# A change to a kernel

A Trainium2 kernel in raw Bass. Each change is traced through the code before it is run; then its result is given, and at the end why.

## The inputs

The reference program's inputs, by name, type and shape:

~~~text
x: float32 [3125, 128]
src: int32 [100000]
dst: int32 [100000]
edge_attr_64: float32 [100000, 64]
edge_weight: float32 [100000]
node_vec: float32 [3125]
L0_gnn_W_fc: float32 [8, 128, 16]
L0_gnn_a_l: float32 [8, 16]
L0_gnn_a_r: float32 [8, 16]
L0_gnn_ln_gamma: float32 [128]
L0_gnn_ln_beta: float32 [128]
L0_gnn_W1: float32 [128, 512]
L0_gnn_b1: float32 [512]
L0_gnn_W2: float32 [512, 128]
L0_gnn_b2: float32 [128]
L1_gnn_Wt: float32 [1, 64]
L1_gnn_bt: float32 [64]
L1_gnn_Wq1: float32 [128, 128]
L1_gnn_bq1: float32 [128]
L1_gnn_Wk1: float32 [128, 128]
L1_gnn_bk1: float32 [128]
L1_gnn_Wv1: float32 [128, 128]
L1_gnn_bv1: float32 [128]
L1_gnn_We1: float32 [128, 128]
L1_gnn_Wskip1: float32 [128, 128]
L1_gnn_bskip1: float32 [128]
L1_gnn_Wq2: float32 [128, 128]
L1_gnn_bq2: float32 [128]
L1_gnn_Wk2: float32 [128, 128]
L1_gnn_bk2: float32 [128]
L1_gnn_Wv2: float32 [128, 128]
L1_gnn_bv2: float32 [128]
L1_gnn_We2: float32 [128, 128]
L1_gnn_Wskip2: float32 [128, 128]
L1_gnn_bskip2: float32 [128]
L2_gnn_Wq: float32 [128, 128]
L2_gnn_bq: float32 [128]
L2_gnn_Wk: float32 [128, 128]
L2_gnn_bk: float32 [128]
L2_gnn_Wv: float32 [128, 128]
L2_gnn_bv: float32 [128]
L2_gnn_Wr: float32 [128, 128]
L2_gnn_br: float32 [128]
L3_gnn_Wl1: float32 [128, 128]
L3_gnn_Wr1: float32 [128, 128]
L3_gnn_att1: float32 [8, 16]
L3_gnn_b1: float32 [128]
L3_gnn_g1: float32 [128]
L3_gnn_be1: float32 [128]
L3_gnn_Wl2: float32 [128, 128]
L3_gnn_Wr2: float32 [128, 128]
L3_gnn_att2: float32 [8, 16]
L3_gnn_b2: float32 [128]
L3_gnn_g2: float32 [128]
L3_gnn_be2: float32 [128]
~~~

## The kernel

This version passes the check below. Parts that the changes do not touch are left out, as marked.

~~~python
from contextlib import ExitStack
import numpy as np
import concourse.bass as bass
from concourse import mybir
F32 = mybir.dt.float32
I32 = mybir.dt.int32
BF16 = mybir.dt.bfloat16
ALU = mybir.AluOpType
ACT = mybir.ActivationFunctionType
AX = mybir.AxisListType
P = 128
D = 128
G = 8
HALF = G // 2
# ... lines 15 to 22 left out
TWO_PI_LOW = float(2 * np.pi - 6.28125)
def bc(ap, shape):
    return ap.to_broadcast(shape)
class Plan:
    def __init__(self, nc, ctx, x, src, edge_attr):
# ... lines 28 to 37 left out
        def sb(name, shape, dt=F32):
            return ctx.enter_context(nc.sbuf_tensor(name, shape, dt))
# ... lines 40 to 42 left out
        self.banks = [ctx.enter_context(nc.psum_tensor(f"bank{b}", [P, 512], F32)) for b in range(8)]
        self.ident = sb("ident", [P, P])
        self.ident_b = sb("ident_b", [P, P], BF16)
        self.head8, self.head4 = sb("head8", [P, D]), sb("head4", [P, D])
        self.iota_free, self.iota_free_i = sb("iota_free", [P, P]), sb("iota_free_i", [P, P], I32)
        self.node_id_i = sb("node_id_i", [P, NB], I32)
        self.half_pi = sb("half_pi", [P, 1])
        self.eps = sb("eps", [P, 1])
        self.one = sb("one", [P, 1])
# ... lines 52 to 77 left out
def wait(eng, sem, value):
    if isinstance(value, int) and value <= 0:
        return
    eng.wait_ge(sem, value)
def settle(eng, passed):
    eng.sem_inc(passed, 1)
class Stage:
# ... lines 85 to 109 left out
    def tensor(self, ctx, name, shape, dt=F32):
        return ctx.enter_context(self.nc.sbuf_tensor(self.name(name), shape, dt))
# ... lines 112 to 120 left out
def setup_graph(nc, pl, sems, x, src, dst, edge_weight, node_vec):
    sem = Stage(nc, sems)
# ... lines 123 to 128 left out
    with ExitStack() as ctx:
        def sb(name, shape, dt=F32):
            return sem.tensor(ctx, name, shape, dt)
# ... lines 132 to 142 left out
        neg = sb("neg", [P, TB, 2 * P])
# ... lines 144 to 181 left out
        before = sb("before", [P, NB])
# ... lines 183 to 188 left out
        tables, marks, rows = sem("tables_stored"), sem("marks_stored"), sem("rows_stored")
# ... lines 190 to 203 left out
        with nc.Block() as block:
            @block.sync
            def _(sp):
# ... lines 207 to 241 left out
                sp.dma_start(pl.neg_tab.rearrange("(g p) w -> p g w", p=P), neg[:, :, :]).then_inc(marks, 16)
                sp.wait_ge(rows_copied, 1)
                sp.dma_start(pl.row_tab.rearrange("(k p) -> k p", p=P), tile_rows_t[:, :]).then_inc(rows, 16)
                sp.wait_ge(rows, 16)
# ... lines 246 to 281 left out
            def _(act):
                act.wait_ge(made, 16)
                act.activation(node_row, node_row_i, ACT.Copy).then_inc(node_row_ready, 1)
            @block.vector
            def _(v):
# ... lines 287 to 317 left out
                v.tensor_reduce(n_starts[:, :], start[:, :, :], AX.X, ALU.add).then_inc(starts_ready, 1)
# ... lines 319 to 361 left out
                for half, (lo, hi) in enumerate(halves):
# ... lines 363 to 365 left out
                    link(v.tensor_reduce(cnt[:, h], hit[:, h, :], AX.X, ALU.add))
                    link(v.tensor_scalar(pe_pos[:, h], cnt[:, h], -1.0, None, ALU.add))
                    link(v.tensor_tensor(hit[:, h, :], bc(pl.iota_free[:, :].unsqueeze(1), [P, n, P]),
                                         bc(pe_pos[:, h].unsqueeze(2), [P, n, P]), ALU.is_equal))
                    link(v.tensor_tensor(hit[:, h, :], hit[:, h, :], found[:, h, P:2 * P], ALU.mult))
                    link(v.tensor_reduce(lr_sel[:, h], hit[:, h, :], AX.X, ALU.add))
# ... lines 372 to 391 left out
                link(v.tensor_tensor(compact[:, :], compact[:, :], bc(n_run[:, NB - 1:NB], [P, NB]), ALU.add))
# ... lines 393 to 397 left out
            def _(pe):
                sem.clear_last(pe)
                def shift(bank, vals, n, done):
                    pe.matmul(ps[bank][:, 0:n], shift_m[:, :], vals[:, 0:n], start=True, stop=True)
                    pe.matmul(ps[bank][:, 64:64 + n - 1], corner_m[:, :], vals[:, 0:n - 1], start=True, stop=True
                              ).then_inc(done, 1)
                def prefix(bank, vals, n, done):
                    pe.matmul(ps[bank][:, 0:n], below_m[:, :], vals[:, 0:n], start=True, stop=True)
                    pe.matmul(ps[bank][:, 64:64 + n], ones_m[:, :], vals[:, 0:n], start=True, stop=True
                              ).then_inc(done, 1)
# ... lines 408 to 422 left out
                pe.transpose(ps[3][0:2 * TB, 0:P], tile_rows[:, :], pl.ident[:, :]).then_inc(rows_turned, 1)
                pe.wait_ge(dl_ready, 1)
                for n, tiles in enumerate((src_f, dl[:, :, P:2 * P], last_in_tile, weight)):
                    for half in range(2):
                        wait(pe, turned_used, 2 * n + half - 1)
                        lo, hi = (0, 4) if half == 0 else (4, TB)
                        for g in range(lo, hi):
                            ins = pe.transpose(ps[4 + half][:, (g - lo) * P:(g - lo + 1) * P], tiles[:, g, :],
                                               pl.ident[:, :])
# ... lines 432 to 437 left out
def edge_sweep(nc, pl, sems, kind, H, tab, q_tab, part_tab, last_rows, scale, w):
    sem = Stage(nc, sems)
    TW = tab.shape[1]
    QW = q_tab.shape[1]
    C = D // H
    R = G * H
    W = D + 2 * H
    NG = pl.NG
    QB = 1 if kind == "gat" else 2
    PAIR = 2
    NPAIR = G // PAIR
    S = SLOTS
    act_builds = kind in ("tconv", "gatv2")
    with ExitStack() as ctx:
        def sb(name, shape, dt=F32):
            return sem.tensor(ctx, name, shape, dt)
        rows = [sb(f"rows{u}", [P, G, TW]) for u in range(S)]
        qwin = [sb(f"qwin{u}", [P, G, QW]) for u in range(S)]
# ... lines 456 to 473 stand in the diff
            rel = sb("rel", [P, G])
            attr = [sb(f"attr{u}", [P, G, D]) for u in range(S)]
            ang, turns = sb("ang", [P, G, 64]), sb("turns", [P, G, 64])
# ... lines 477 to 487 stand in the diff
        last_got, passes = sem.lasting("last_gathered")
        done_blocks = (NG - 1) // (P // G)
        q_loaded = [sem(f"q_loaded{u}") for u in range(S)]
        neg_loaded = [sem(f"neg_loaded{u}") for u in range(S)]
        part_stored = [sem(f"part_stored{u}") for u in range(S)]
# ... lines 493 to 496 left out
        hot_copied = sem("hot_copied")
        hot_cast = sem("hot_cast")
        q_done = sem("q_done")
        q_used = sem("q_used")
        alpha_done = sem("alpha_done")
        alpha_turned = sem("alpha_turned")
# ... lines 503 to 526 stand in the diff
            for i, k, u in ring[:FIRST]:
                body(i, k, u, i)
            with eng.Fori(2, LAST // S) as j:
                for u in range(S):
                    body(j * S + u, j, u, FIRST + u)
            for i, k, u in ring[LAST:]:
                body(i, k, u, i)
        def near(i, k, u, n, d):
            return i + d, k + (u + d) // S, (u + d) % S, n + d
        def has(n, d=0):
            return 0 <= n + d < NG
        with nc.Block() as block:
            @block.sync
            def _(sp):
                window = [sp.alloc_register(sem.name(f"window{t}")) for t in range(G)]
                def load(i, k, u, n):
                    if n >= S:
                        wait(sp, q_done, (i - S + 1) * QB)
# ... lines 545 to 550 left out
                    marks = pl.neg_tab[bass.ds(i * G, G), :].unsqueeze(1)
                    sp.dma_start(neg[u][:, :], bc(marks, [G, H, 2 * P])).then_inc(neg_loaded[u], 16)
                    if kind == "tconv":
                        sp.dma_start(attr_t[u][:, :], pl.attr_tab[bass.ds(i * P, P), :]).then_inc(attr_loaded[u], 16)
                def load_messages(i, k, u, n):
                    if n >= S:
                        wait(sp, attr_turned, 2 * (i - S + 1))
                    if n < NG - 1:
                        src_ap = pl.edge_attr[bass.ds(i * (G * P), G * P), :].rearrange("(t p) c -> p t c", p=P)
                        sp.dma_start(attr[u][:, :, 64:D], src_ap).then_inc(attr_loaded[u], 16)
# ... lines 561 to 564 left out
                    if full:
                        sp.dma_start(attr[u][:, 0:full, 64:D],
                                     pl.edge_attr[base:base + full * P, :].rearrange("(t p) c -> p t c", p=P)
                                     ).then_inc(attr_loaded[u], 16)
                    if pl.E > base + full * P:
                        sp.dma_start(attr[u][0:pl.E - base - full * P, full, 64:D],
                                     pl.edge_attr[base + full * P:pl.E, :]).then_inc(attr_loaded[u], 16)
                def store_parts(i, k, u, n):
                    wait(sp, part_copied, (i + 1) * NPAIR)
                    out = part_tab[bass.ds(i * (G * P), G * P), :].rearrange("(t p) w -> p t w", p=P)
                    sp.dma_start(out, part[u][:, :, :]).then_inc(part_stored[u], 16)
                def store_attr(i, k, u, n):
                    wait(sp, attr_copied, 2 * (i + 1))
                    sp.dma_start(pl.attr_tab[bass.ds(i * P, P), :], attr_t[u % 2][:, :]).then_inc(attr_stored[u % 2], 16)
                def body(*g):
                    n = g[3]
                    if has(n, 2):
                        load(*near(*g, 2))
                    if kind == "gat" and has(n):
                        load_messages(*g)
                    if kind == "gat" and has(n, -3):
                        store_attr(*near(*g, -3))
                    if has(n, -2):
                        store_parts(*near(*g, -2))
# ... lines 589 to 594 left out
                if kind == "gat":
# ... lines 596 to 598 left out
            def _(pool):
                def gather(i, k, u, n):
                    if n >= S:
                        wait(pool, msg_done, 3 * (i - S + 1))
                    wait(pool, idx_ready, i + 1)
                    settle(pool, pool_passed)
                    for t in range(G):
                        pool.indirect_dma_start(out=rows[u][:, t, :], out_offset=None, in_=tab,
                                                in_offset=bass.IndirectOffsetOnAxis(ap=idx[u][:, t:t + 1], axis=0)
                                                ).then_inc(gathered[u], 16)
                def body(*g):
                    if has(g[3], 2):
                        gather(*near(*g, 2))
# ... lines 612 to 617 left out
            @block.scalar
            def _(act):
                def indices(i, k, u, n):
                    if n >= S:
                        wait(act, gathered[u], 16 * G * k)
# ... lines 623 to 633 stand in the diff
                        wait(act, part_done, NPAIR * (i - S + 1))
                    act.activation(hot[u][:, :, :], hot_b[u % 2][:, :, :], ACT.Copy).then_inc(hot_cast, 1)
                def measure(i, k, u, n, half):
                    if n >= 1:
                        wait(act, hot_built, i)
                    for t in range(half * HALF, (half + 1) * HALF):
                        ins = act.activation(gap[:, t, :], pl.iota_free[:, :], ACT.Abs, scale=-1.0,
                                             bias=pl.rank_col[:, bass.ds(i * G + t, 1)])
                    if half:
                        ins.then_inc(gap_done, 1)
                def build_hot(i, k, u, n):
                    wait(act, gap_done, i + 1)
                    if n >= 2:
                        wait(act, hot_turned, i - 1)
                        wait(act, hot_cast, i - 1)
                    act.activation(hot_b[u % 2][:, :, :], gap[:, :, :], ACT.Relu, scale=-1.0, bias=pl.one[:, 0:1]
                                   ).then_inc(hot_built, 1)
                def exps(i, k, u, n):
                    wait(act, diff_done, i + 1)
# ... lines 653 to 663 stand in the diff
                    wait(act, part_done, NPAIR * i + c + 1)
# ... lines 665 to 683 stand in the diff
                        exps(*near(*g, -1))
                    if act_builds and has(n, 2):
# ... lines 686 to 702 stand in the diff
                        build_hot(*near(*g, 2))
# ... lines 704 to 709 stand in the diff
                indices(0, 0, 0, 0)
                indices(1, 0, 1, 1)
                indices(2, 0, 2, 2)
                if act_builds:
                    for i in range(2):
                        for half in range(2):
# ... lines 716 to 723 stand in the diff
                sem.clear_last(pe)
                def turn_hot(i, k, u, n):
# ... lines 726 to 735 stand in the diff
                    wait(pe, q_loaded[u], 16 * G * (k + 1))
                    if kind == "tconv":
                        wait(pe, attr_loaded[u], 16 * (k + 1))
                    per = G // QB
                    for h in range(QB):
                        if n >= 1:
                            wait(pe, q_used, QB * (i - 1) + h + 1)
                        if kind == "tconv":
                            if n >= 1:
                                wait(pe, e_used, 2 * (i - 1) + h + 1)
                            for t in range(h * per, (h + 1) * per):
                                pe.matmul(e_ps[h][:, (t - h * per) * D:(t - h * per + 1) * D],
                                          attr_t[u][:, t * P:(t + 1) * P], w["We"][:, :], start=True, stop=True)
                        for t in range(h * per, (h + 1) * per):
                            ins = pe.matmul(q_ps[h][:, (t - h * per) * QW:(t - h * per + 1) * QW], hot_t[:, t, :],
                                            qwin[u][:, t, :], start=True, stop=True)
                        ins.then_inc(q_done, 1)
                def turn_probs(i, k, u, n):
                    wait(pe, exp_done, i + 1)
                    settle(pe, pe_passed)
                    pe.transpose(max_ps, seg_max[:, :], pl.ident[0:R, 0:R])
                    pe.transpose(prob_ps, prob[:, :], pl.ident[0:R, 0:R]).then_inc(prob_turned, 1)
# ... lines 758 to 792 stand in the diff
                        turn_hot(*near(*g, 1))
                    if has(n, -2):
# ... lines 795 to 806 stand in the diff
                        spread(*near(*g, 1))
                turn_hot(0, 0, 0, 0)
                spread(0, 0, 0, 0)
                bodies(pe, body)
# ... lines 811 to 830 stand in the diff
                    v.tensor_tensor_scan(seg_max[:, ::-1], neg[u][:, 2 * P - 1:P - 1:-1], fwd[:, ::-1], 0.0,
                                         ALU.add, ALU.max).then_inc(max_done, 1)
                    wait(v, max_done, i + 1)
# ... lines 834 to 925 stand in the diff
                bodies(v, body)
        sem.close()
    return last_got, passes, done_blocks
def gather_last(pool, pl, part_tab, last_rows, got, first, end):
    for g in range(first, end):
        pool.indirect_dma_start(out=last_rows[:, g, :], out_offset=None, in_=part_tab[0:min(end * P, pl.TT) * P, :],
                                in_offset=bass.IndirectOffsetOnAxis(ap=pl.tile_last_i[:, g:g + 1], axis=0)
                                ).then_inc(got, 16)
def node_stage(nc, pl, sems, merge=None, after=None, vectors=(), norm_input=False, proj=None, pieces=(), out=None,
               ffn=None):
    sem = Stage(nc, sems)
# ... lines 937 to 940 left out
    most = max(hi - lo for lo, hi in chunks)
    ps = pl.banks
    HALVES = ((0, 4), (4, TB))
    if merge:
        H, scale, last_rows, (last_got, merges, done_blocks) = merge
        W = D + 2 * H
        C = D // H
        head = pl.head8 if H == 8 else pl.head4
        part_tab = pl.part_tab[H]
    if proj:
        weights, biases, dest, gat = proj
        n_out = len(weights)
        n_cols = sum(d in ("k", "v", "xl", "z") for d in dest)
        TW = D + 16 if gat else D * n_cols
        table = pl.gat_tab if gat else (pl.kv_tab if n_cols == 2 else pl.xl_tab)
        q_tab = pl.er_tab if gat else pl.q_tab
    with ExitStack() as ctx:
        def sb(name, shape, dt=F32):
            return sem.tensor(ctx, name, shape, dt)
        if merge:
# ... lines 961 to 964 left out
            first = sb("first", [P, TB, W])
# ... lines 966 to 970 left out
            own = sb("own", [P, NB, W])
            share, weight = sb("share", [P, NB, H]), sb("weight", [P, NB, H])
            att = pl.hn if after == "ffn" else own[:, :, 0:D]
# ... lines 974 to 999 left out
        rows = [sb(f"row{n}", [P, D]) for n in range(len(vectors))]
# ... lines 1001 to 1003 left out
        if proj:
            wcat = sb("wcat", [P, n_out * D])
            bias = sb("bias", [P, n_out * D])
            ht = [sb(f"ht{u}", [P, P]) for u in range(2)]
            q_rows = sb("q_rows", [P, NB, 8 if gat else D])
            t_rows = sb("t_rows", [P, NB, TW])
            if gat:
                a_l, a_r, prod = sb("a_l", [P, D]), sb("a_r", [P, D]), sb("prod", [P, most, D])
# ... lines 1012 to 1039 left out
        with nc.Block() as block:
            @block.sync
            def _(sp):
                for t, a in zip(rows, vectors):
                    sp.dma_start(t[:, :], a.partition_broadcast(P)).then_inc(vectors_loaded, 16)
                if proj:
# ... lines 1046 to 1051 left out
                    for n, b in enumerate(biases):
                        if b is not None:
                            sp.dma_start(bias[:, n * D:(n + 1) * D], b.partition_broadcast(P)).then_inc(loaded, 16)
# ... lines 1055 to 1068 left out
                if merge:
                    def move_firsts(cols, done, load):
                        def move(tile, rows):
                            dst, src = (tile, rows) if load else (rows, tile)
                            sp.dma_start(dst, src).then_inc(done, 16)
# ... lines 1074 to 1127 left out
            def _(pe):
# ... lines 1129 to 1158 left out
                if proj:
# ... lines 1160 to 1162 left out
                    def turn(b):
                        pe.wait_ge(block_ready, b + 1)
                        wait(pe, turned_copied, b - 1)
                        pe.transpose(in_ps[b % 2][:, 0:P], x_in[:, b, :], pl.ident[:, :]).then_inc(turned, 1)
# ... lines 1167 to 1176 left out
                def ffn_turn(b):
                    wait(pe, ffn_copied, b - 1)
                    pe.transpose(ps[b % 2][:, 0:P], pl.hn[:, b, :], pl.ident[:, :]).then_inc(ffn_turned, 1)
# ... lines 1180 to 1214 left out
            def _(act):
                def tiles():
# ... lines 1217 to 1224 left out
                    act.activation(keep_e[:, :], keep[:, :], ACT.Exp, scale=scale).then_inc(exps_ready, 1)
                    act.activation(take_e[:, :], take[:, :], ACT.Exp, scale=scale).then_inc(exps_ready, 1)
                    act.wait_ge(join_args, 1)
                    act.activation(f_own[:, :, :], d_own[:, :, :], ACT.Exp, scale=scale).then_inc(join_exps, 1)
                    act.activation(f_run[:, :, :], d_run[:, :, :], ACT.Exp, scale=scale).then_inc(join_exps, 1)
                norms = [0]
                def roots(c):
# ... lines 1232 to 1234 left out
                    act.activation(std[:, lo:hi], moments[:, lo:hi, 1], ACT.Sqrt, bias=pl.eps[:, 0:1]).then_inc(std_ready, 1)
# ... lines 1236 to 1239 left out
                def ffn_copy(b):
                    act.wait_ge(ffn_turned, b + 1)
                    wait(act, hidden_done, b - 1)
                    act.activation(ffn_t[b % 2][:, :], ps[b % 2][:, 0:P], ACT.Copy).then_inc(ffn_copied, 1)
                def ffn_relu(b):
                    act.wait_ge(hidden_done, b + 1)
                    wait(act, ffn_done, b - 1)
                    for k in range(PARTS):
                        ins = act.activation(hidden[b % 2][:, k, :], hidden_ps[b % 2][:, k * P:(k + 1) * P], ACT.Relu,
                                             bias=b1_col[:, k:k + 1])
# ... lines 1250 to 1259 left out
                def inputs(c):
                    act.wait_ge(input_ready, c + 1)
                    def put(b):
                        if norm_input:
                            act.activation(x_in[:, b, :], pl.x_sb[:, b, :], ACT.Relu, scale=rstd[:, b:b + 1],
                                           bias=shift[:, b:b + 1]).then_inc(block_ready, 1)
                        elif after == "norm":
                            act.activation(x_in[:, b, :], att[:, b, :], ACT.Identity, scale=rstd[:, b:b + 1],
                                           bias=shift[:, b:b + 1]).then_inc(block_ready, 1)
# ... lines 1269 to 1272 left out
                    for b in range(lo, hi):
# ... lines 1274 to 1277 left out
                        act.activation(ht[b % 2][:, :], in_ps[b % 2][:, 0:P], ACT.Copy).then_inc(turned_copied, 1)
# ... lines 1279 to 1297 left out
            def _(v):
# ... lines 1299 to 1363 left out
                def use(c):
# ... lines 1365 to 1386 left out
                    flat = "p b d -> p (b d)"
# ... lines 1388 to 1427 left out
                if after == "norm":
                    v.wait_ge(cols_loaded, 32)
                    v.tensor_copy(beta_wide[:, :], bc(beta_col[:, :], [P, P])).then_inc(beta_ready, 1)
# ... lines 1431 to 1469 left out
def gnn_kernel(nc, a, out):
    sems = {"sets": ([], []), "left": [], "lasting": {}, "stages": 0}
    with ExitStack() as ctx:
        pl = Plan(nc, ctx, a["x"], a["src"], a["edge_attr_64"])
        def tile(c, name, shape):
            return c.enter_context(nc.sbuf_tensor(name, shape, F32))
        last_flat = tile(ctx, "last_rows", [P, pl.TB * (D + 16)])
        last_rows = {H: last_flat[:, 0:pl.TB * (D + 2 * H)].rearrange("p (g w) -> p g w", w=D + 2 * H) for H in (8, 4)}
        def sweep(kind, H, tab, q_tab, scale, w):
            return H, scale, last_rows[H], edge_sweep(nc, pl, sems, kind, H, tab, q_tab, pl.part_tab[H], last_rows[H], scale, w)
# ... lines 1480 to 1501 left out
        node_stage(nc, pl, sems, merge=parts, after="stream", norm_input=True,
                   proj=([w["Wq"], w["Wk"], w["Wv"], w["Wr"]], [w["bq"], w["bk"], w["bv"], w["br"]],
                         ["q", "k", "v", "res"], None))
# ... lines 1505 to 1509 left out
                v = tile(c, "att" + n, [P, D])
# ... lines 1511 to 1517 left out
        node_stage(nc, pl, sems, merge=parts, after="norm_stream", vectors=post("2"), out=out)
# ... lines 1519 to 1532 left out
~~~

## The check

Each version is built for the chip and then run in the instruction-level simulator with its race detector on. The run must end, and the outputs must be finite and agree with the reference within bounds. A version can fail by a data race, a semaphore race, a deadlock, NaN or inf, wrong values, a read of memory that it has not written, or a refusal by the build. The simulator fills memory that was never written with NaN and refuses most reads of bytes that still belong to an earlier tile.

## Change 1, to the kernel above

~~~diff
--- before.py
+++ after.py
@@ -456,18 +456,15 @@
         neg = [sb(f"neg{u}", [R, 2 * P]) for u in range(S)]
         idx = [sb(f"idx{u}", [P, G], I32) for u in range(S)]
         hot = [sb(f"hot{u}", [P, G, P]) for u in range(S)]
-        if kind != "gat":
-            hot_b = [sb(f"hot_b{u}", [P, G, P], BF16) for u in range(2)]
+        hot_b = [sb(f"hot_b{u}", [P, G, P], BF16) for u in range(2)]
         if act_builds:
             gap = sb("gap", [P, G, P], BF16)
         hot_t = sb("hot_t", [P, G, P])
         alpha = sb("alpha", [P, G, H])
-        fwd = sb("fwd", [R, P])
         seg_max = sb("seg_max", [R, P])
         diff = sb("diff", [R, P])
         prob = sb("prob", [R, P])
-        pm = sb("pm", [P, 2 * R])
-        msg = sb("msg", [P, G, W])
+        msg = [sb(f"msg{u}", [P, G, W]) for u in range(2)]
         part = [sb(f"part{u}", [P, G, W]) for u in range(S)]
         prod = [sb(f"prod{h}", [P, HALF, D]) for h in range(2)]
         if kind == "gat":
@@ -477,11 +474,16 @@
             ang2 = [sb(f"ang2{u}", [P, G, 64]) for u in range(S)]
         if kind in ("gat", "tconv"):
             attr_t = [sb(f"attr_t{u}", [P, G * P]) for u in range(2 if kind == "gat" else S)]
-        hot_ps = [pl.banks[0], pl.banks[2]] if kind == "gat" else [pl.banks[0][:, :].bitcast(BF16)]
+        hot_ps = pl.banks[0][:, :].bitcast(BF16)
         q_ps = [pl.banks[1], pl.banks[2]]
         e_ps = [pl.banks[3], pl.banks[4]]
+        if kind == "gat":
+            ang_ps, turn_ps = pl.banks[2], pl.banks[3]
+        const = pl.banks[4]
+        iota_ps, Wt_ps, bt_ps, att_ps = const[:, 0:P], const[:, P:P + 64], const[:, P + 64:2 * P], const[:, P:2 * P]
         small = pl.banks[5]
         alpha_t = small[0:R, 0:P]
+        fwd = small[0:R, 3 * P:4 * P]
         prob_ps, max_ps = small[:, P:P + R], small[:, P + R:P + 2 * R]
         part_ps = [pl.banks[6], pl.banks[7]]
         gathered = [sem.indirect(f"gathered{u}") for u in range(S)]
@@ -503,24 +505,27 @@
         fwd_done, max_done, diff_done = sem("fwd_done"), sem("max_done"), sem("diff_done")
         exp_done = sem("exp_done")
         prob_turned = sem("prob_turned")
-        prob_copied = sem("prob_copied")
+        const_ready = sem("const_ready")
         msg_done = sem("msg_done")
         part_done = sem("part_done")
         part_copied = sem("part_copied")
         pool_passed, pe_passed = sem("pool_passed"), sem("pe_passed")
         step = sem("score_step")
-        STEPS = {"gat": 7, "gatv2": 4}.get(kind, 0)
+        STEPS = {"gat": 6, "gatv2": 2}.get(kind, 0)
         if kind in ("gat", "tconv"):
             attr_loaded = [sem(f"attr_loaded{u}") for u in range(S)]
         if kind == "gat":
             attr_stored = [sem(f"attr_stored{u}") for u in range(2)]
             angle_done = sem("angle_done")
+            folded = sem("folded")
             cos_done = sem("cos_done")
             attr_turned = sem("attr_turned")
             attr_copied = sem("attr_copied")
             tail_zeroed = sem("tail_zeroed")
         if kind == "tconv":
             e_used = sem("e_used")
+        if kind == "gatv2":
+            added, slope_done = sem("added"), sem("slope_done")
         ring = [(i, i // S, i % S) for i in range(NG + 3)]
         FIRST, LAST = 2 * S, (NG - 3) // S * S
         def bodies(eng, body):
@@ -623,11 +628,8 @@
                     act.activation(idx[u][:, :], pl.src_col[:, bass.ds(i * G, G)], ACT.Copy).then_inc(idx_ready, 1)
                 def copy_hot(i, k, u, n):
                     wait(act, hot_turned, i + 1)
-                    per = G // len(hot_ps)
-                    for h, bank in enumerate(hot_ps):
-                        ins = act.activation(hot_t[:, h * per:(h + 1) * per, :],
-                                             bank[:, 0:per * P].rearrange("p (t e) -> p t e", t=per), ACT.Copy)
-                    ins.then_inc(hot_copied, 1)
+                    act.activation(hot_t[:, :, :], hot_ps[:, 0:G * P].rearrange("p (t e) -> p t e", t=G), ACT.Copy
+                                   ).then_inc(hot_copied, 1)
                 def cast_hot(i, k, u, n):
                     wait(act, hot_built, i + 1)
                     if n >= S:
@@ -653,11 +655,11 @@
                     if n >= 1:
                         wait(act, prob_turned, i)
                     act.activation(prob[:, :], diff[:, :], ACT.Exp, scale=scale).then_inc(exp_done, 1)
-                def copy_probs(i, k, u, n):
-                    wait(act, prob_turned, i + 1)
-                    if n >= 1:
-                        wait(act, msg_done, 3 * i)
-                    act.activation(pm[:, :], small[:, P:P + 2 * R], ACT.Copy).then_inc(prob_copied, 1)
+                def slopes(i, k, u, n):
+                    for h in range(2):
+                        wait(act, added, 2 * i + h + 1)
+                        act.activation(prod[h][:, :, :].rearrange("p t d -> p (t d)"), q_ps[h][:, :], ACT.Copy, scale=0.2
+                                       ).then_inc(slope_done, 1)
                 def copy_parts(i, k, u, n, c):
                     if n >= S and c == 0:
                         wait(act, part_stored[u], 16 * k)
@@ -665,19 +667,21 @@
                     act.activation(part[u][:, PAIR * c:PAIR * (c + 1), :],
                                    part_ps[c % 2][:, 0:PAIR * W].rearrange("p (t w) -> p t w", t=PAIR), ACT.Copy
                                    ).then_inc(part_copied, 1)
+                def folds(i, k, u, n):
+                    wait(act, angle_done, i + 1)
+                    act.activation(ang2[u][:, :, :], ang2[u][:, :, :], ACT.Abs).then_inc(folded, 1)
                 def cosines(i, k, u, n):
-                    wait(act, angle_done, i + 1)
+                    wait(act, folded, i + 1)
                     if n >= S:
                         wait(act, attr_turned, 2 * (i - S + 1))
-                    act.activation(attr[u][:, :, 0:64], ang2[u][:, :, :], ACT.Sin, bias=pl.half_pi[:, 0:1]
+                    act.activation(attr[u][:, :, 0:64], ang2[u][:, :, :], ACT.Sin, scale=-1.0, bias=pl.half_pi[:, 0:1]
                                    ).then_inc(cos_done, 1)
-                def copy_attr(i, k, u, n):
-                    if n >= 2:
+                def copy_attr(i, k, u, n, h):
+                    if n >= 2 and h == 0:
                         wait(act, attr_stored[u % 2], 16 * (2 * k + u // 2))
-                    for h in range(2):
-                        wait(act, attr_turned, 2 * i + h + 1)
-                        act.activation(attr_t[u % 2][:, h * HALF * P:(h + 1) * HALF * P], e_ps[h][:, :], ACT.Copy
-                                       ).then_inc(attr_copied, 1)
+                    wait(act, attr_turned, 2 * i + h + 1)
+                    act.activation(attr_t[u % 2][:, h * HALF * P:(h + 1) * HALF * P], turn_ps[:, :], ACT.Copy
+                                   ).then_inc(attr_copied, 1)
                 def body(*g):
                     u, n = g[2:]
                     if has(n, -1):
@@ -686,17 +690,19 @@
                         measure(*near(*g, 2), 0)
                     if has(n, 1):
                         copy_hot(*near(*g, 1))
+                    if kind == "gatv2" and has(n):
+                        slopes(*g)
                     if has(n, -2):
                         copy_parts(*near(*g, -2), 0)
                         copy_parts(*near(*g, -2), 1)
-                    if has(n, -1):
-                        copy_probs(*near(*g, -1))
+                    if kind == "gat" and has(n, -3):
+                        copy_attr(*near(*g, -3), 0)
                     if has(n, -2):
                         for c in range(2, NPAIR):
                             copy_parts(*near(*g, -2), c)
                     if kind == "gat" and has(n, -3):
-                        copy_attr(*near(*g, -3))
-                    if kind != "gat" and has(n, 1):
+                        copy_attr(*near(*g, -3), 1)
+                    if has(n, 1):
                         cast_hot(*near(*g, 1))
                     if act_builds and has(n, 2):
                         measure(*near(*g, 2), 1)
@@ -704,6 +710,9 @@
                     if has(n, 3):
                         indices(*near(*g, 3))
                     if kind == "gat" and u % 2 == 0:
+                        for d in (-2, -1):
+                            if has(n, d):
+                                folds(*near(*g, d))
                         for d in (-2, -1):
                             if has(n, d):
                                 cosines(*near(*g, d))
@@ -716,8 +725,7 @@
                             measure(i, 0, i, i, half)
                         build_hot(i, 0, i, i)
                 copy_hot(0, 0, 0, 0)
-                if kind != "gat":
-                    cast_hot(0, 0, 0, 0)
+                cast_hot(0, 0, 0, 0)
                 bodies(act, body)
             @block.tensor
             def _(pe):
@@ -726,10 +734,8 @@
                     wait(pe, hot_built, i + 1)
                     if n >= 1:
                         wait(pe, hot_copied, i)
-                    per = G // len(hot_ps)
-                    one_hot, ident = (hot[u], pl.ident) if kind == "gat" else (hot_b[u % 2], pl.ident_b)
                     for t in range(G):
-                        ins = pe.transpose(hot_ps[t // per][:, t % per * P:(t % per + 1) * P], one_hot[:, t, :], ident[:, :])
+                        ins = pe.transpose(hot_ps[:, t * P:(t + 1) * P], hot_b[u % 2][:, t, :], pl.ident_b[:, :])
                     ins.then_inc(hot_turned, 1)
                 def spread(i, k, u, n):
                     wait(pe, hot_copied, i + 1)
@@ -758,35 +764,32 @@
                 def turn_alpha(i, k, u, n):
                     wait(pe, alpha_done, QB * (i + 1))
                     if n >= 1:
-                        wait(pe, prob_copied, i)
+                        wait(pe, msg_done, 3 * i)
                     settle(pe, pe_passed)
                     pe.transpose(alpha_t, alpha[:, :, :].rearrange("p t h -> p (t h)"), pl.ident[:, :]
                                  ).then_inc(alpha_turned, 1)
                 def sum_parts(i, k, u, n, c):
                     if c == 0:
-                        if kind != "gat":
-                            wait(pe, hot_cast, i + 1)
+                        wait(pe, hot_cast, i + 1)
                         wait(pe, msg_done, 3 * (i + 1))
                     if n >= 1 or c >= 2:
                         wait(pe, part_copied, NPAIR * i + c - 1)
                     for t in range(PAIR):
                         ins = pe.matmul(part_ps[c % 2][:, t * W:(t + 1) * W], hot[u][:, PAIR * c + t, :],
-                                        msg[:, PAIR * c + t, :], start=True, stop=True)
+                                        msg[u % 2][:, PAIR * c + t, :], start=True, stop=True)
                     ins.then_inc(part_done, 1)
-                def turn_attr(i, k, u, n):
+                def turn_attr(i, k, u, n, h):
                     wait(pe, cos_done, i + 1)
                     if n < NG - 1:
                         wait(pe, attr_loaded[u], 16 * (k + 1))
                     else:
                         rest = pl.E - (NG - 1) * G * P
                         wait(pe, attr_loaded[u], 16 * (k + (rest >= P) + (rest % P > 0)))
-                    for h in range(2):
-                        if n >= 1:
-                            wait(pe, attr_copied, 2 * (i - 1) + h + 1)
-                        for t in range(HALF):
-                            ins = pe.transpose(e_ps[h][:, t * P:(t + 1) * P], attr[u][:, h * HALF + t, :],
-                                               pl.ident[:, :])
-                        ins.then_inc(attr_turned, 1)
+                    if n >= 1 or h:
+                        wait(pe, attr_copied, 2 * i + h)
+                    for t in range(HALF):
+                        ins = pe.transpose(turn_ps[:, t * P:(t + 1) * P], attr[u][:, h * HALF + t, :], pl.ident[:, :])
+                    ins.then_inc(attr_turned, 1)
                 def body(*g):
                     n = g[3]
                     if has(n, 1):
@@ -795,12 +798,14 @@
                         sum_parts(*near(*g, -2), 0)
                         sum_parts(*near(*g, -2), 1)
                     if kind == "gat" and has(n, -3):
-                        turn_attr(*near(*g, -3))
+                        turn_attr(*near(*g, -3), 0)
                     if has(n, -1):
                         turn_probs(*near(*g, -1))
                     if has(n, -2):
                         for c in range(2, NPAIR):
                             sum_parts(*near(*g, -2), c)
+                    if kind == "gat" and has(n, -3):
+                        turn_attr(*near(*g, -3), 1)
                     if has(n):
                         turn_alpha(*g)
                     if has(n, 1):
@@ -811,20 +816,16 @@
             @block.vector
             def _(v):
                 def build_hot(i, k, u, n):
-                    if kind == "gat":
-                        if n >= S:
-                            wait(v, part_done, NPAIR * (i - S + 1))
-                    elif n >= 2:
+                    if n >= 2:
                         wait(v, hot_turned, i - 1)
                         wait(v, hot_cast, i - 1)
-                    out = hot[u] if kind == "gat" else hot_b[u % 2]
-                    v.tensor_tensor(out[:, :, :], bc(pl.iota_free[:, :].unsqueeze(1), [P, G, P]),
+                    v.tensor_tensor(hot_b[u % 2][:, :, :], bc(iota_ps.unsqueeze(1), [P, G, P]),
                                     bc(pl.rank_col[:, bass.ds(i * G, G)].unsqueeze(2), [P, G, P]),
                                     ALU.is_equal).then_inc(hot_built, 1)
                 def maxima(i, k, u, n):
                     wait(v, alpha_turned, i + 1)
                     wait(v, neg_loaded[u], 16 * (k + 1))
-                    v.tensor_tensor_scan(fwd[:, :], neg[u][:, 0:P], alpha_t, 0.0, ALU.add, ALU.max).then_inc(fwd_done, 1)
+                    v.tensor_tensor_scan(fwd, neg[u][:, 0:P], alpha_t, 0.0, ALU.add, ALU.max).then_inc(fwd_done, 1)
                     wait(v, fwd_done, i + 1)
                     if n >= 1:
                         wait(v, prob_turned, i)
@@ -834,92 +835,122 @@
                     if n >= 1:
                         wait(v, exp_done, i)
                     v.tensor_tensor(diff[:, :], alpha_t, seg_max[:, :], ALU.subtract).then_inc(diff_done, 1)
-                def stepper(i):
-                    at = [0]
+                def stepper(i, done=0):
+                    at = [done]
                     def then(ins):
                         at[0] += 1
                         ins.then_inc(step, 1)
                         wait(v, step, i * STEPS + at[0])
                     return then
-                def scores(i, k, u, n):
-                    wait(v, gathered[u], 16 * G * (k + 1))
+                def scores_gat(i, k, u, n):
                     if n >= 1:
                         wait(v, alpha_turned, i)
-                    if kind == "gat":
-                        wait(v, q_done, i + 1)
-                        s = prod[0][:, 0, 0:G * H].rearrange("p (t h) -> p t h", h=H)
-                        v.tensor_tensor(s, q_ps[0][:, 0:G * H].rearrange("p (t h) -> p t h", h=H),
-                                        rows[u][:, :, D:D + H], ALU.add).then_inc(q_used, 1)
-                        wait(v, q_used, i + 1)
-                        v.scalar_tensor_tensor(alpha[:, :, :], s, 0.01, s, ALU.mult, ALU.max).then_inc(alpha_done, 1)
-                        return
-                    then = stepper(i)
-                    for h in range(2):
-                        wait(v, q_done, 2 * i + h + 1)
-                        t0, t1 = h * HALF, (h + 1) * HALF
-                        q = q_ps[h][:, :].rearrange("p (t d) -> p t d", t=HALF)
-                        if kind == "tconv":
-                            e = e_ps[h][:, :].rearrange("p (t d) -> p t d", t=HALF)
-                            kv = rows[u][:, t0:t1, :].rearrange("p t (a d) -> p t a d", a=2)
-                            v.tensor_tensor(kv, kv, bc(e.unsqueeze(2), [P, HALF, 2, D]), ALU.add).then_inc(e_used, 1)
-                            wait(v, e_used, 2 * i + h + 1)
-                        if kind == "gatv2":
-                            v.tensor_tensor(prod[h][:, :, :], q, rows[u][:, t0:t1, :], ALU.add).then_inc(q_used, 1)
-                            wait(v, q_used, 2 * i + h + 1)
-                            flat = prod[h][:, :, :].rearrange("p t d -> p (t d)")
-                            then(v.scalar_tensor_tensor(flat, flat, 0.2, flat, ALU.mult, ALU.max))
-                            then(v.tensor_tensor(prod[h][:, :, :], prod[h][:, :, :],
-                                                 bc(w["att"][:, :].unsqueeze(1), [P, HALF, D]), ALU.mult))
-                        else:
-                            v.tensor_tensor(prod[h][:, :, :], q, rows[u][:, t0:t1, 0:D], ALU.mult).then_inc(q_used, 1)
-                            wait(v, q_used, 2 * i + h + 1)
+                    wait(v, q_done, i + 1)
+                    s = prod[0][:, 0, 0:G * H].rearrange("p (t h) -> p t h", h=H)
+                    v.tensor_tensor(s, q_ps[0][:, 0:G * H].rearrange("p (t h) -> p t h", h=H),
+                                    rows[u][:, :, D:D + H], ALU.add).then_inc(q_used, 1)
+                    wait(v, q_used, i + 1)
+                    v.scalar_tensor_tensor(alpha[:, :, :], s, 0.01, s, ALU.mult, ALU.max).then_inc(alpha_done, 1)
+                def scores(i, k, u, n, h):
+                    if h == 0:
+                        wait(v, gathered[u], 16 * G * (k + 1))
+                        if n >= 1:
+                            wait(v, alpha_turned, i)
+                    wait(v, q_done, 2 * i + h + 1)
+                    t0, t1 = h * HALF, (h + 1) * HALF
+                    q = q_ps[h][:, :].rearrange("p (t d) -> p t d", t=HALF)
+                    if kind == "tconv":
+                        e = e_ps[h][:, :].rearrange("p (t d) -> p t d", t=HALF)
+                        kv = rows[u][:, t0:t1, :].rearrange("p t (a d) -> p t a d", a=2)
+                        v.tensor_tensor(kv, kv, bc(e.unsqueeze(2), [P, HALF, 2, D]), ALU.add).then_inc(e_used, 1)
+                        wait(v, e_used, 2 * i + h + 1)
+                    if kind == "gatv2":
+                        v.tensor_tensor(q, q, rows[u][:, t0:t1, :], ALU.add).then_inc(added, 1)
+                    else:
+                        v.tensor_tensor(prod[h][:, :, :], q, rows[u][:, t0:t1, 0:D], ALU.mult).then_inc(q_used, 1)
+                        wait(v, q_used, 2 * i + h + 1)
                         v.tensor_reduce(alpha[:, t0:t1, :], prod[h][:, :, :].rearrange("p t (h c) -> p t h c", c=C),
                                         AX.X, ALU.add).then_inc(alpha_done, 1)
+                def weigh(i, k, u, n, h):
+                    then = stepper(i, h)
+                    wait(v, slope_done, 2 * i + h + 1)
+                    t0, t1 = h * HALF, (h + 1) * HALF
+                    flat = prod[h][:, :, :].rearrange("p t d -> p (t d)")
+                    v.tensor_tensor(flat, q_ps[h][:, :], flat, ALU.max).then_inc(q_used, 1)
+                    wait(v, q_used, 2 * i + h + 1)
+                    then(v.tensor_tensor(prod[h][:, :, :], prod[h][:, :, :], bc(att_ps.unsqueeze(1), [P, HALF, D]), ALU.mult))
+                    v.tensor_reduce(alpha[:, t0:t1, :], prod[h][:, :, :].rearrange("p t (h c) -> p t h c", c=C),
+                                    AX.X, ALU.add).then_inc(alpha_done, 1)
                 def angles(i, k, u, n):
+                    wait(v, gathered[u], 16 * G * (k + 1))
                     then = stepper(i)
                     fl = "p t c -> p (t c)"
-                    a, tn = ang[:, :, :].rearrange(fl), turns[:, :, :].rearrange(fl)
+                    a, tn = ang_ps[:, :], turns[:, :, :].rearrange(fl)
+                    a3 = a.rearrange("p (t c) -> p t c", t=G)
                     then(v.tensor_tensor(rel[:, :], rows[u][:, :, D + H], pl.weight_col[:, bass.ds(i * G, G)], ALU.subtract))
                     then(v.tensor_tensor(ang[:, :, :], bc(rel[:, :].unsqueeze(2), [P, G, 64]),
-                                         bc(w["Wt"][:, :].unsqueeze(1), [P, G, 64]), ALU.mult))
-                    then(v.tensor_tensor(ang[:, :, :], ang[:, :, :], bc(w["bt"][:, :].unsqueeze(1), [P, G, 64]), ALU.add))
+                                         bc(Wt_ps.unsqueeze(1), [P, G, 64]), ALU.mult))
+                    then(v.tensor_tensor(a3, ang[:, :, :], bc(bt_ps.unsqueeze(1), [P, G, 64]), ALU.add))
                     then(v.tensor_scalar(tn, a, float(1 / (2 * np.pi)), MAGIC, ALU.mult, ALU.add))
                     then(v.tensor_scalar(tn, tn, MAGIC, None, ALU.subtract))
                     then(v.scalar_tensor_tensor(a, tn, -TWO_PI_HIGH, a, ALU.mult, ALU.add))
-                    then(v.scalar_tensor_tensor(a, tn, -TWO_PI_LOW, a, ALU.mult, ALU.add))
                     if n >= S:
                         wait(v, cos_done, i - S + 1)
-                    v.scalar_tensor_tensor(ang2[u][:, :, :].rearrange(fl), a, -1.0, a, ALU.mult, ALU.min
+                    v.scalar_tensor_tensor(ang2[u][:, :, :].rearrange(fl), tn, -TWO_PI_LOW, a, ALU.mult, ALU.add
                                            ).then_inc(angle_done, 1)
                 def messages(i, k, u, n):
-                    wait(v, prob_copied, i + 1)
-                    if n >= 1:
-                        wait(v, part_done, NPAIR * i)
+                    out = msg[u % 2]
+                    wait(v, prob_turned, i + 1)
+                    if n >= 2:
+                        wait(v, part_done, NPAIR * (i - 1))
                     vals = rows[u][:, :, TW - D:TW] if kind in ("tconv", "mha") else rows[u][:, :, 0:D]
-                    p = pm[:, 0:R].rearrange("p (t h) -> p t h", h=H)
-                    v.tensor_copy(msg[:, :, D:D + H], p).then_inc(msg_done, 1)
-                    v.tensor_tensor(msg[:, :, 0:D].rearrange("p t (h c) -> p t h c", c=C),
+                    p = prob_ps.rearrange("p (t h) -> p t h", h=H)
+                    v.tensor_copy(out[:, :, D:D + H], p).then_inc(msg_done, 1)
+                    v.tensor_tensor(out[:, :, 0:D].rearrange("p t (h c) -> p t h c", c=C),
                                     vals.rearrange("p t (h c) -> p t h c", c=C),
                                     bc(p.unsqueeze(3), [P, G, H, C]), ALU.mult).then_inc(msg_done, 1)
-                    v.tensor_tensor(msg[:, :, D + H:W], pm[:, R:2 * R].rearrange("p (t h) -> p t h", h=H),
+                    v.tensor_tensor(out[:, :, D + H:W], max_ps.rearrange("p (t h) -> p t h", h=H),
                                     bc(pl.last_col[:, bass.ds(i * G, G)].unsqueeze(2), [P, G, H]), ALU.mult
                                     ).then_inc(msg_done, 1)
                 def body(*g):
                     n = g[3]
                     if has(n, -1):
                         maxima(*near(*g, -1))
-                    if has(n):
-                        scores(*g)
                     if kind == "gat":
                         if has(n):
                             angles(*g)
                         if n == NG - 1:
                             v.wait_ge(attr_turned, 2 * (NG - S))
                             v.memset(attr[(NG - 1) % S][:, :, 64:D], 0.0).then_inc(tail_zeroed, 1)
-                    if has(n, -1):
-                        messages(*near(*g, -1))
+                        if has(n, -1):
+                            messages(*near(*g, -1))
+                        if has(n):
+                            scores_gat(*g)
+                    else:
+                        if has(n):
+                            scores(*g, 0)
+                            if kind == "gatv2":
+                                scores(*g, 1)
+                        if has(n, -1):
+                            messages(*near(*g, -1))
+                        if has(n):
+                            if kind == "gatv2":
+                                weigh(*g, 0)
+                                weigh(*g, 1)
+                            else:
+                                scores(*g, 1)
                     if not act_builds and has(n, 2):
                         build_hot(*near(*g, 2))
+                if not act_builds:
+                    ins = v.tensor_copy(iota_ps, pl.iota_free[:, :])
+                    if kind == "gat":
+                        v.tensor_copy(Wt_ps, w["Wt"][:, :])
+                        ins = v.tensor_copy(bt_ps, w["bt"][:, :])
+                    ins.then_inc(const_ready, 1)
+                    v.wait_ge(const_ready, 1)
+                if kind == "gatv2":
+                    v.tensor_copy(att_ps, w["att"][:, :]).then_inc(const_ready, 1)
+                    v.wait_ge(const_ready, 1)
                 if not act_builds:
                     build_hot(0, 0, 0, 0)
                     build_hot(1, 0, 1, 1)
~~~

### Trace

1. The diff in order.
   - Tiles: `hot_b` for every kind; `fwd` and `pm` leave SBUF; `msg` becomes two tiles.
   - PSUM: `hot_ps` is bank 0 as BF16. For gat, `ang_ps` is bank 2 and `turn_ps` bank 3. Constants go to bank 4, `fwd` to bank 5 columns 384:512.
   - Semaphores: `const_ready` replaces `prob_copied`; `folded`, `added`, `slope_done` are new; `STEPS` is 6 and 2.
   - Scalar: one-piece `copy_hot`, new `slopes` and `folds`, `Sin` with `scale=-1.0`, `copy_attr` split by half, `copy_probs` removed.
   - Tensor: BF16 `turn_hot`, `turn_alpha` waits on `msg_done`, `turn_attr` split by half.
   - Vector: `scores` split, `weigh` new, `angles` and `messages` on PSUM, body reordered, constants copied first.

2. Do the bank roles overlap within a kind? gat has `QB = 1`, so it uses `q_ps[0]` (bank 1), leaving bank 2 to `ang_ps`, which only Vector touches. Bank 3 is `turn_ps`; bank 4 is read by Vector alone. tconv uses `e_ps[1]` = bank 4, but `act_builds` is true there and it is not gatv2, so neither constant copy runs. mha and gatv2 never write `e_ps`. `hot_ps` needs 8 × 128 × 2 = 2048 bytes, one bank. The roles are disjoint.

3. Operand rules. The Trainium skill's PSUM page allows a Vector instruction one tensor input from PSUM. `build_hot`: `iota_ps` with SBUF `rank_col`. Scans: `neg` with `alpha_t`, then `neg` with `fwd`. `a3`: SBUF `ang` plus `bt_ps`. Both reductions: SBUF `tn` with PSUM `a`. `weigh`: `q_ps[h]` with SBUF `flat`, then `prod[h]` with `att_ps`. `messages`: `prob_ps` with rows, `max_ps` with `last_col`. Each has one. Vector's PSUM writes (`fwd`, `q`, `a3`, `a`, constants) are FP32.

4. Bank 5 lost its intermediary `copy_probs`. Could PE write it while Vector reads? For block 5, `turn_alpha` waits `msg_done` 15, so all three messages of block 4 have read `prob_ps` and `max_ps`. It then raises `alpha_turned` to 6; `maxima(5)` waits 6, writes `fwd`, waits `fwd_done` 6, reads it reversed, then makes `diff`. `turn_probs(5)` waits `exp_done` 6, after `diff_done` 6. `messages(5)` waits `prob_turned` 6. Block 0 has no earlier reader, and the last block has no later `turn_alpha`. Each handover of the bank has a semaphore.

5. `msg` slots. `messages(5)` writes `msg[1]` after `part_done` 4·4 = 16, which covers blocks 0 to 3, the previous user of slot 1 included. `sum_parts(5)` waits `msg_done` 18 and reads `msg[u % 2]`; SLOTS is hidden, but `2 * k + u // 2` in `copy_attr` presumes S = 4, so u and i share parity.

6. gat's new hot path. `build_hot(5)` waits `hot_turned` 4 and `hot_cast` 4, so block 3 has released `hot_b[1]`. `cast_hot(5)` waits `part_done` 4·2 = 8, freeing `hot[1]` from block 1. `sum_parts` waits `hot_cast`. Prelude `cast_hot(0)` is now unconditional and body i casts i + 1, so every block is cast. Is there a cycle? Vector body i needs the cast of block i, made in Scalar body i − 1 after part copies of i − 3; those rest on messages of i − 3, Vector body i − 2. Dependencies point backwards.

7. gatv2. `scores(i, h)` writes `q_ps[h]` in place and raises `added`; `slopes` waits 2i+h+1, reads that bank, writes `prod[h]`; `weigh` waits `slope_done` 2i+h+1. Can `slopes(5)` overwrite `prod[0]` while the reduce of block 4 reads it? `scores(5, 0)` first waits `alpha_turned` 5, and that transpose waited `alpha_done` 10, both reduces of block 4. `q_used` now comes from the maximum, after `slope_done`, so PE's refill at `q_used` 2(i−1)+h+1 follows every reader. Stepper values: h = 0 waits 2i+1, h = 1 waits 2i+2, agreeing with `STEPS` 2. While Scalar reads bank 2 Vector may use bank 1 or 5, never bank 2.

8. Could gatv2's order hang? `slopes(i)` precedes `copy_parts(i-2, ...)`. It needs `added`, hence `q_done` from PE body i − 1 and `maxima(i-1)`. `messages(i-1)` needs `turn_probs(i-1)`, ahead of which are only `turn_hot(i+1)` and parts 0 and 1 of i − 2, with `part_copied` up to 4(i−2). PE parts 2 and 3 wait for copies after `slopes(i)`, which do not wait for them. No cycle. tconv puts `messages(i-1)` between halves; it needs nothing from half 1.

9. gat angles. The `then` calls are `rel`, `ang`, `a3`, two on `tn`, then `a`: six. The last write signals `angle_done` after waiting `cos_done` i−3. `folds` waits `angle_done`, takes |x|; `cosines` waits `folded` and computes sin(π/2 − |x|), equal to the former sin(π/2 + min(−x, x)). The moved `gathered` wait stands first in `angles`, ahead of `scores_gat`. The next trip's `ang_ps` write comes at its third step, on the same queue as the reader and behind several waited steps.

10. `turn_ps` single bank. `turn_attr(5, 0)` waits `attr_copied` 10, `turn_attr(5, 1)` waits 11; `copy_attr` waits `attr_turned` 11 and 12. PE order is parts 0, 1, turn 0, probs, parts 2, 3, turn 1; Scalar order is copies 0, 1, attr 0, copies 2, 3, attr 1. They match. At n = NG−1 the memset waits 2(NG−4), met by PE body NG−2. `attr_stored` stays at half 0, before both writes.

11. Constants. gat raises `const_ready` only on the third copy. Do the first two count as landed? The PSUM page calls the Vector queue strict FIFO, and an attached increment fires on completion; the existing Scalar `gap` chain likewise signals only on its last write. `w["Wt"]` and `w["att"]` were already read with no wait in the stage. `ident_b`'s writer is in left-out setup lines.

12. Space: msg adds 4608 bytes at H = 8; gat also adds 4096 for `hot_b`, less 1024. With four slots the gat stage's tiles come to about 116 KiB. Resident tiles depend on hidden NB, so no total can be formed.

13. No printed line yields a failure. The riskiest access is PE's rewrite of bank 5 after `copy_probs` went; `wait(pe, msg_done, 3 * i)` closes it. Residual doubt lies in hidden space and in builder treatment of the new PSUM operands. The forecast is a pass.

Verdict before the run: it passes the check (chance of passing: 77 in 100).

### Result

The version passed the check. It also gave the right result on a Trainium2 chip.

## Why change 1 passed

A near version was refused by the build:

~~~text
AssertionError: tensor_tensor: in0 and in1 cannot both be in PSUM; an instruction reads at most one non-scalar input from PSUM (copy one to SBUF first)
  line 927, in _: bodies(v, body)
  line 530, in bodies: body(i, k, u, i)
  line 901, in body: angles(*g)
  line 872, in angles: then(v.tensor_tensor(a3, a3, bc(bt_ps.unsqueeze(1), [P, G, 64]), ALU.add))
~~~

From that version to this one (the hunks that bear on the fault; 8 others are left out):

~~~diff
--- before.py
+++ after.py
@@ -471,5 +471,5 @@
             rel = sb("rel", [P, G])
             attr = [sb(f"attr{u}", [P, G, D]) for u in range(S)]
-            turns = sb("turns", [P, G, 64])
+            ang, turns = sb("ang", [P, G, 64]), sb("turns", [P, G, 64])
             ang2 = [sb(f"ang2{u}", [P, G, 64]) for u in range(S)]
         if kind in ("gat", "tconv"):
@@ -479,7 +479,7 @@
         e_ps = [pl.banks[3], pl.banks[4]]
         if kind == "gat":
-            ang, turn_ps = pl.banks[2], pl.banks[3]
+            ang_ps, turn_ps = pl.banks[2], pl.banks[3]
         const = pl.banks[4]
-        iota_ps, Wt_ps, bt_ps = const[:, 0:P], const[:, P:P + 64], const[:, P + 64:2 * P]
+        iota_ps, Wt_ps, bt_ps, att_ps = const[:, 0:P], const[:, P:P + 64], const[:, P + 64:2 * P], const[:, P:2 * P]
         small = pl.banks[5]
         alpha_t = small[0:R, 0:P]
@@ -653,4 +656,9 @@
                         wait(act, prob_turned, i)
                     act.activation(prob[:, :], diff[:, :], ACT.Exp, scale=scale).then_inc(exp_done, 1)
+                def slopes(i, k, u, n):
+                    for h in range(2):
+                        wait(act, added, 2 * i + h + 1)
+                        act.activation(prod[h][:, :, :].rearrange("p t d -> p (t d)"), q_ps[h][:, :], ACT.Copy, scale=0.2
+                                       ).then_inc(slope_done, 1)
                 def copy_parts(i, k, u, n, c):
                     if n >= S and c == 0:
@@ -660,9 +668,12 @@
                                    part_ps[c % 2][:, 0:PAIR * W].rearrange("p (t w) -> p t w", t=PAIR), ACT.Copy
                                    ).then_inc(part_copied, 1)
+                def folds(i, k, u, n):
+                    wait(act, angle_done, i + 1)
+                    act.activation(ang2[u][:, :, :], ang2[u][:, :, :], ACT.Abs).then_inc(folded, 1)
                 def cosines(i, k, u, n):
-                    wait(act, angle_done, i + 1)
+                    wait(act, folded, i + 1)
                     if n >= S:
                         wait(act, attr_turned, 2 * (i - S + 1))
-                    act.activation(attr[u][:, :, 0:64], ang2[u][:, :, :], ACT.Sin, bias=pl.half_pi[:, 0:1]
+                    act.activation(attr[u][:, :, 0:64], ang2[u][:, :, :], ACT.Sin, scale=-1.0, bias=pl.half_pi[:, 0:1]
                                    ).then_inc(cos_done, 1)
                 def copy_attr(i, k, u, n, h):
@@ -851,12 +866,18 @@
                         wait(v, e_used, 2 * i + h + 1)
                     if kind == "gatv2":
-                        flat = q_ps[h][:, :]
-                        then(v.tensor_tensor(q, q, rows[u][:, t0:t1, :], ALU.add))
-                        then(v.scalar_tensor_tensor(flat, flat, 0.2, flat, ALU.mult, ALU.max))
-                        v.tensor_tensor(prod[h][:, :, :], q, bc(w["att"][:, :].unsqueeze(1), [P, HALF, D]), ALU.mult
-                                        ).then_inc(q_used, 1)
+                        v.tensor_tensor(q, q, rows[u][:, t0:t1, :], ALU.add).then_inc(added, 1)
                     else:
                         v.tensor_tensor(prod[h][:, :, :], q, rows[u][:, t0:t1, 0:D], ALU.mult).then_inc(q_used, 1)
+                        wait(v, q_used, 2 * i + h + 1)
+                        v.tensor_reduce(alpha[:, t0:t1, :], prod[h][:, :, :].rearrange("p t (h c) -> p t h c", c=C),
+                                        AX.X, ALU.add).then_inc(alpha_done, 1)
+                def weigh(i, k, u, n, h):
+                    then = stepper(i, h)
+                    wait(v, slope_done, 2 * i + h + 1)
+                    t0, t1 = h * HALF, (h + 1) * HALF
+                    flat = prod[h][:, :, :].rearrange("p t d -> p (t d)")
+                    v.tensor_tensor(flat, q_ps[h][:, :], flat, ALU.max).then_inc(q_used, 1)
                     wait(v, q_used, 2 * i + h + 1)
+                    then(v.tensor_tensor(prod[h][:, :, :], prod[h][:, :, :], bc(att_ps.unsqueeze(1), [P, HALF, D]), ALU.mult))
                     v.tensor_reduce(alpha[:, t0:t1, :], prod[h][:, :, :].rearrange("p t (h c) -> p t h c", c=C),
                                     AX.X, ALU.add).then_inc(alpha_done, 1)
@@ -865,17 +886,16 @@
                     then = stepper(i)
                     fl = "p t c -> p (t c)"
-                    a, tn = ang[:, :], turns[:, :, :].rearrange(fl)
+                    a, tn = ang_ps[:, :], turns[:, :, :].rearrange(fl)
                     a3 = a.rearrange("p (t c) -> p t c", t=G)
                     then(v.tensor_tensor(rel[:, :], rows[u][:, :, D + H], pl.weight_col[:, bass.ds(i * G, G)], ALU.subtract))
-                    then(v.tensor_tensor(a3, bc(rel[:, :].unsqueeze(2), [P, G, 64]),
+                    then(v.tensor_tensor(ang[:, :, :], bc(rel[:, :].unsqueeze(2), [P, G, 64]),
                                          bc(Wt_ps.unsqueeze(1), [P, G, 64]), ALU.mult))
-                    then(v.tensor_tensor(a3, a3, bc(bt_ps.unsqueeze(1), [P, G, 64]), ALU.add))
+                    then(v.tensor_tensor(a3, ang[:, :, :], bc(bt_ps.unsqueeze(1), [P, G, 64]), ALU.add))
                     then(v.tensor_scalar(tn, a, float(1 / (2 * np.pi)), MAGIC, ALU.mult, ALU.add))
                     then(v.tensor_scalar(tn, tn, MAGIC, None, ALU.subtract))
                     then(v.scalar_tensor_tensor(a, tn, -TWO_PI_HIGH, a, ALU.mult, ALU.add))
-                    then(v.scalar_tensor_tensor(a, tn, -TWO_PI_LOW, a, ALU.mult, ALU.add))
                     if n >= S:
                         wait(v, cos_done, i - S + 1)
-                    v.scalar_tensor_tensor(ang2[u][:, :, :].rearrange(fl), a, -1.0, a, ALU.mult, ALU.min
+                    v.scalar_tensor_tensor(ang2[u][:, :, :].rearrange(fl), tn, -TWO_PI_LOW, a, ALU.mult, ALU.add
                                            ).then_inc(angle_done, 1)
                 def messages(i, k, u, n):
~~~

The place most easily broken is Vector arithmetic moved into PSUM. The message states the rule, and the PSUM skill page agrees: a Vector instruction reads at most one non-scalar input from PSUM. The page adds that on trn2 a second such input reads as zeros with no error.

The near version had `ang` in `pl.banks[2]`, so `v.tensor_tensor(a3, a3, bc(bt_ps.unsqueeze(1), ...), ALU.add)` read bank 2 and bank 4 together. This is the call the message names.

Here the product goes to the SBUF tile `ang[:, :, :]`. The sum `v.tensor_tensor(a3, ang[:, :, :], bc(bt_ps.unsqueeze(1), [P, G, 64]), ALU.add)` then has one PSUM input and writes `a3` to bank 2.

The near version doubled PSUM inputs in two more places: `flat, 0.2, flat` on `q_ps[h]`, and `a, -1.0, a` with `ALU.min`. The build stopped before reporting either, so their refusal is likely but not run. `slopes` on Scalar followed by `v.tensor_tensor(flat, q_ps[h][:, :], flat, ALU.max)` replaces the first. `folds` with `ACT.Abs` replaces the second. Both reductions pair SBUF `tn` with PSUM `a`.

The bank 5 handover is held by `wait(pe, msg_done, 3 * i)`.

The trace in hindsight. Step 3 decided it: it went through most of the new PSUM operands (the `Wt_ps` product and the in-place `q` sum, each with one PSUM input, are among those not listed), found one PSUM input in each, and covered the very sum that the near version got wrong. Steps 4 and 7 closed the bank handovers.

Step 7's list of banks is short by one: while Scalar reads bank 2, `weigh` may also read `att_ps` in bank 4, which is still not bank 2.

The recount agrees: six `then` calls for gat, `part_done` 16 and `msg_done` 15 for block 5, 4608 and 4096 bytes, and 118688 bytes (about 116 KiB) for gat with four slots.

Step 5's slot parity and step 12's sum rest on the unprinted `SLOTS`. Step 11 leaned on left-out lines for `ident_b` and the weights. The result settles the doubts of step 13: the space sufficed, the builder took the new PSUM operands, and the chip gave the right result.

To carry over. When a change moves Vector intermediates or constants into PSUM, list both tensor inputs of every instruction that reads them. An in-place operand and a broadcast constant that both lie in PSUM break the one-input rule, even in different banks.
